# A change to a kernel

A Trainium2 kernel in raw Bass. Each change is traced through the code before it is run; then its result is given, and at the end why.

## The inputs

From the reference program:

~~~python
kernel_name = 'mk_prb_d2_jaxref_r8_e3fe69'
~~~

The reference program's inputs, by name, type and shape:

~~~text
L0_attn_x: float32 [8, 512, 128]
L0_attn_Wqkv: float32 [384, 128]
L0_attn_bqkv: float32 [384]
L0_attn_gq: float32 [128]
L0_attn_gk: float32 [128]
L0_attn_Wout: float32 [128, 128]
L0_attn_bout: float32 [128]
L0_attn_gout: float32 [128]
L0_ffn_weight: float32 [128, 128]
L0_ffn_bias: float32 [128]
L1_attn_key: float32 [256, 2, 128]
L1_attn_value: float32 [256, 2, 128]
L1_attn_mag_q: float32 []
L1_attn_dir_q: float32 [128, 128]
L1_attn_A_q: float32 [8, 128]
L1_attn_B_q: float32 [128, 8]
L1_attn_bias_q: float32 [128]
L1_attn_mag_v: float32 []
L1_attn_dir_v: float32 [128, 128]
L1_attn_A_v: float32 [8, 128]
L1_attn_B_v: float32 [128, 8]
L1_attn_bias_v: float32 [128]
L1_attn_k_w: float32 [128, 128]
L1_attn_k_b: float32 [128]
L1_attn_out_w: float32 [128, 128]
L1_attn_out_b: float32 [128]
L1_ffn_w_gate: float32 [16, 128]
L1_ffn_w1_e: float32 [16, 64, 128]
L1_ffn_w3_e: float32 [16, 64, 128]
L1_ffn_w2_e: float32 [16, 128, 64]
L1_ffn_w1_s: float32 [128, 128]
L1_ffn_w3_s: float32 [128, 128]
L1_ffn_w2_s: float32 [128, 128]
~~~

## The kernel

This version passes the check below. Parts that the changes do not touch are left out, as marked.

~~~python
from contextlib import ExitStack
import numpy as np
import concourse.bass as bass
from concourse import mybir
ALU = mybir.AluOpType
ACT = mybir.ActivationFunctionType
AX_X = mybir.AxisListType.X
F32 = mybir.dt.float32
F32R = mybir.dt.float32r
I32 = mybir.dt.int32
P = 128
NB, L, D = 8, 512, 128
NJ = L // P
NT = NB * NJ
H, HD = 16, 8
# ... lines 16 to 19 left out
NE, EF = 16, 64
NG, EG = 4, NE // 4
TOPG, TOPK = 2, 4
NH = NT // 2
NPAIR = 6
NS = NE * EF // P + 1
FW = NS * P
QKV = 3 * D
QKVG = QKV + NE
# ... lines 29 to 33 left out
SCALE = HD ** -0.5
NSLOT = 2 * NJ
TH = NB // 2
# ... lines 37 to 40 left out
def build(nc, d, out):
    with ExitStack() as ctx:
        def sb(name, shape, dt=F32):
            return ctx.enter_context(nc.sbuf_tensor(name, shape, dt))
        early = ctx.enter_context(ExitStack())
        def sba(name, shape, dt=F32):
            return early.enter_context(nc.sbuf_tensor(name, shape, dt))
        def bank(name):
            return ctx.enter_context(nc.psum_tensor(name, [P, 512], F32))
        def sem(name):
            return ctx.enter_context(nc.semaphore(name))
        def bc(ap, axis, n):
            ap = ap.unsqueeze(axis)
            shape = list(ap.shape)
            shape[axis] = n
            return ap.to_broadcast(shape)
        def f32(ap):
            return ap.bitcast(F32)
# ... lines 59 to 62 left out
        x = sb("x", [P, NB, NJ, D])
        ident = sb("ident", [P, P])
        qkv2 = sb("qkv2", [P, NB, NJ, QKVG])
        xT_hi = sb("xT_hi", [P, NB, NJ, P], F32R)
        xT_lo = sb("xT_lo", [P, NB, NJ, P], F32R)
        w1_hi = sb("w1_hi", [P, FW], F32R)
        w1_lo = sb("w1_lo", [P, FW], F32R)
        w3_hi = sb("w3_hi", [P, FW], F32R)
        w3_lo = sb("w3_lo", [P, FW], F32R)
        w2 = sb("w2", [P, NS, D])
        wout2 = sb("wout2", [P, D])
        bout2 = sb("bout2", [P, 1])
        tri = sb("tri", [P, NG, NG])
# ... lines 76 to 88 stand in the diff
        wout = sba("wout", [P, D])
        wd = sba("wd", [P, D])
        wdT = sba("wdT", [P, D])
# ... lines 92 to 97 stand in the diff
        bias2 = sba("bias2", [P, NBIAS], F32R)
        bias_qkv = bias2[:, 0:QKV]
        bias_out = bias2[:, QKV:QKV + D]
        bias_ffn = bias2[:, QKV + D:QKV + 2 * D]
        bias_l1 = bias2[:, QKV + 2 * D:NBIAS]
# ... lines 103 to 108 left out
        vu_n = sba("vu_n", [P, 4, 2])
        w_l1 = sba("w_l1", [P, QKVG])
        wl1_hi = sba("wl1_hi", [P, QKVG], F32R)
        wl1_lo = sba("wl1_lo", [P, QKVG], F32R)
# ... lines 113 to 117 left out
        sq_dump = sba("sq_dump", [P, NJ, D])
        xn2 = sba("xn2", [P, NJ, D])
        amax = sba("amax", [P, 3, NJ * NBLK])
# ... lines 121 to 136 stand in the diff
        def tiles(b):
            return b[:, :].rearrange("p (j f) -> p j f", j=NJ)
        ld_x = [sem(f"ld_x{n}") for n in range(3)]
# ... lines 140 to 148 left out
        ld_sel = sem("ld_sel")
        ld_tri = sem("ld_tri")
        waited = {nc.sync.engine: sem("waited_sp"), nc.gpsimd.engine: sem("waited_pool")}
# ... lines 152 to 168 left out
        w1_hi_ready = sem("w1_hi_ready")
        w1_ready = sem("w1_ready")
        w3_hi_ready = sem("w3_hi_ready")
        w3_ready = sem("w3_ready")
# ... lines 173 to 177 left out
        LNV, RSQ = 2, 5
# ... lines 179 to 190 left out
        qkv_rope = sem("qkv_rope")
        rope_sum = sem("rope_sum")
# ... lines 193 to 210 left out
        xn2T_hi = sem("xn2T_hi")
        xn2T_lo = sem("xn2T_lo")
        xT_kept = sem("xT_kept")
# ... lines 214 to 238 stand in the diff
        attT = sb("attT", [P, TH, P])
        yT = sb("yT", [P, TH, P])
        fin = sb("fin", [P, 2, TH, D])
# ... lines 242 to 253 stand in the diff
        combT_ps = sem("combT_ps")
        combT_ready = sem("combT_ready")
        sel_zeroed = sem("sel_zeroed")
        g_ps = sem("g_ps")
        u_ps = sem("u_ps")
        c_ps = sem("c_ps")
        sg_ready = sem("sg_ready")
# ... lines 261 to 268 left out
        p_ready = sem("p_ready")
        pv_prod = sem("pv_prod")
        pv_red = sem("pv_red")
# ... lines 272 to 276 left out
        fin_ready = sem("fin_ready")
        fin_free = sem("fin_free")
        xTs_free = sem("xTs_free")
        stored = sem("stored")
        STEPS = NB + 4
# ... lines 282 to 285 left out
        def run(i, k, part):
            c = chunk(i, k)
            if c is not None:
                part(c)
# ... lines 290 to 298 left out
        def l1_bank(c, j):
            if isinstance(c, int) and c >= LAST_L1:
                return (Q2, Q0, Q1)[(NJ * (c - LAST_L1) + j) % 3]
            return Q2
        def pipeline(eng, step, last_step=None):
            for i in range(STEPS - 1):
                step(i)
            (last_step or step)(STEPS - 1)
        def at(i, n):
            return isinstance(i, int) and i == n
        def after_first(i):
            return not isinstance(i, int) or i > 0
        def before_last(i):
            return not isinstance(i, int) or i < STEPS - 1
        def upto(c):
# ... lines 314 to 329 stand in the diff
            eng.sem_inc(waited[eng.engine], 1)
        block = ctx.enter_context(nc.Block())
        @block.sync
        def _(sp):
            xv = d["x"].rearrange("b (j p) f -> p b j f", p=P)
            sp.dma_start(x[:, 0], xv[:, 0]).then_inc(ld_x[0], 16)
            sp.dma_start(wqkv[:, :], d["wqkvT"]).then_inc(ld_w0, 16)
            sp.dma_start(rope_c[:, :, 0, :], d["c_cos"]).then_inc(ld_rope, 16)
            sp.dma_start(x[:, 1], xv[:, 1]).then_inc(ld_x[1], 16)
            sp.wait_ge(ld_w0, 48)
            sp.dma_start(x[:, 2:NB], xv[:, 2:NB]).then_inc(ld_x[2], 16)
            sp.dma_start(wraw[:, 0:FW - P], d["w1T"]).then_inc(ld_w1, 16)
            sp.dma_start(wraw[:, FW - P:FW], d["w1sT"]).then_inc(ld_w1, 16)
            sp.dma_start(w2[:, 0:NS - 1, :], d["w2T"].rearrange("(s p) h -> p s h", p=P)).then_inc(ld_w2, 16)
            sp.dma_start(w2[:, NS - 1, :], d["w2sT"]).then_inc(ld_w2, 16)
            sp.dma_start(wout2[:, :], d["wout2T"]).then_inc(ld_w2, 16)
            sp.dma_start(bout2[:, :], d["bout2"].rearrange("(p a) -> p a", a=1)).then_inc(ld_w2, 16)
            sp.dma_start(tri[:, :, :], d["c_tri"]).then_inc(ld_tri, 16)
            sp.sem_inc(xTs_free, 1)
            sp.sem_inc(fin_free, 2)
            for b in range(NB):
                sp.wait_ge(xn2T_hi, b + 1)
                settle(sp)
                sp.dma_start(f32(xT_hi[:, b]), f32(xTs_hi[:, :, :])).then_inc(xT_kept, 16)
                sp.wait_ge(xn2T_lo, b + 1)
                settle(sp)
                sp.dma_start(f32(xT_lo[:, b]), f32(xTs_lo[:, :, :])).then_inc(xT_kept, 16)
                sp.wait_ge(xT_kept, 32 * b + 32)
                sp.sem_inc(xTs_free, 1)
            ov = out.rearrange("b (j p) f -> p b j f", p=P)
# ... lines 360 to 375 stand in the diff
            act.dma_start(wd[:, :], d["w_ffn"]).then_inc(ld_w0, 16)
            act.dma_start(b_sel[:, :], d["c_bsel"]).then_inc(ld_const, 16)
            act.dma_start(ident[:, :], d["c_ident"]).then_inc(ld_const, 16)
# ... lines 379 to 381 left out
            act.dma_start(headmask[:, D:D + H], d["c_headsel"]).then_inc(ld_const, 16)
            def evac(dst, src, wait, free, signal, count=1):
# ... lines 384 to 386 left out
                act.activation(dst, src, ACT.Copy).then_inc(signal, count)
            def weights_l0():
                act.wait_ge(ld_bias, 16 * 4)
                act.wait_ge(ld_const, 64)
                act.activation(b_hi.bitcast(F32R), b_raw, ACT.Copy, scale=b_sel[:, 0:1]).then_inc(b_hi_ready, 1)
# ... lines 392 to 397 left out
            def vu_norm():
                act.wait_ge(vu_norm_ps, 1)
                act.activation(vu_n[:, 0, :], T1[:, 0:2], ACT.Sqrt).then_inc(vu_root, 1)
            def high_part(dst, src, *ready):
                act.wait_ge(*ready[:2])
                act.activation(dst, src, ACT.Copy).then_inc(ready[2], 1)
# ... lines 404 to 412 left out
            def load_w3():
                act.wait_ge(w1_ready, 1)
                act.dma_start(wraw[:, 0:FW - P], d["w3T"]).then_inc(ld_w3, 16)
                act.dma_start(wraw[:, FW - P:FW], d["w3sT"]).then_inc(ld_w3, 16)
            def normalise_tiles(dst, src, k, which):
                for j in which:
                    a = act.activation(dst[:, j, :], src[:, j, :], ACT.Identity, bias=shift[:, k, j:j + 1],
                                       scale=root[:, 4, k * NJ + j:k * NJ + j + 1])
# ... lines 421 to 424 left out
            def xn2_tiles(half):
                return lambda c: normalise_tiles(xn2, x[:, c], 1, (2 * half, 2 * half + 1)).then_inc(xn2_ready, 1)
# ... lines 427 to 430 left out
            def qfT_evac(c):
                act.wait_ge(qfT_ps, c + 1)
                act.activation(qfT[:, :, :], tiles(T1), ACT.Relu).then_inc(qfT_ready, 1)
# ... lines 434 to 437 left out
            def qkv_tile(j):
                def part(c):
                    q = QB[j % 2]
                    act.wait_ge(qkv_rope, NJ * c + j + 1)
# ... lines 442 to 446 left out
                    act.activation(v_ext[:, j, 0:D], q[:, 2 * D:QKV], ACT.Copy).then_inc(qkv_act, 1)
# ... lines 448 to 453 left out
                a.then_inc(out_sq, 1)
            def l1_tile(j):
# ... lines 456 to 466 stand in the diff
                    act.wait_ge(rsqrt_step, RSQ * i)
                run(i, 1, xn_tiles)
# ... lines 469 to 476 left out
                run(i, 4, xn2T_hi_evac)
                run(i, 2, attnT_evac)
# ... lines 479 to 484 stand in the diff
                run(i, 2, out_squares)
                run(i, 4, l1_tile(1))
                run_end(i, 4, l1_tile(2))
                run_end(i, 4, l1_tile(3))
                if at(i, 1):
# ... lines 490 to 501 stand in the diff
                act.activation(root[:, 1, :], root[:, 0, :], ACT.Sqrt).then_inc(rooted, 1)
                l1_tile(0)(NB - 2)
                l1_tile(1)(NB - 2)
                act.wait_ge(rsqrt_step, RSQ * i)
                xn2_tiles(0)(NB - 1)
                xn2_tiles(1)(NB - 1)
# ... lines 508 to 514 stand in the diff
            pipeline(act, step, last_step)
            sigmoid(1)
# ... lines 517 to 523 stand in the diff
                for s in range(NS):
                    act.wait_ge(g_ps, NS * n + s + 1)
                    if s >= 2:
# ... lines 527 to 537 stand in the diff
            def yT_evac(n):
                if isinstance(n, int) and n == 0:
                    return
                act.wait_ge(y_ps, NS * n)
                act.activation(yT[:, :, :], tiles(VK), ACT.Identity, bias=bout2[:, 0:1]).then_inc(yT_ready, 1)
            act.wait_ge(ld_w2, 64)
            slots(act, slot)
            yT_evac(NSLOT)
        @block.gpsimd
        def _(pool):
            pool.memset(ones_raw[:, :], 1.0).then_inc(ones_set, 1)
            pool.memset(v_ext[:, :, D:D + H], 1.0).then_inc(ones_set, 1)
            pool.memset(f32(bias2[:, :]), 0.0).then_inc(bias_zeroed, 1)
            at = 0
            for name, w in (("bqkv", QKV), ("bout", D), ("bffn", D)):
                pool.dma_start(b_raw[:, at:at + w], d[name].partition_broadcast(2)).then_inc(ld_bias, 16)
                at += w
            pool.dma_start(b_raw[:, at:at + QKVG], d["bl1"].partition_broadcast(2)).then_inc(ld_bias, 16)
# ... lines 556 to 567 left out
            pool.dma_start(w_l1[:, QKV:QKVG], d["w_gateT"]).then_inc(ld_dora, 16)
# ... lines 569 to 573 left out
            def mx_round(c):
                pool.wait_ge(mx_m, 2 * c + 2)
                pool.tensor_tensor(mxy[:, :, :], mxy[:, :, :], mxm[:, :, :], ALU.add).then_inc(mx_q, 1)
                pool.wait_ge(mx_q, 2 * c + 1)
                pool.tensor_tensor(mxy[:, :, :], mxy[:, :, :], mxm[:, :, :], ALU.subtract).then_inc(mx_q, 1)
                pool.wait_ge(mx_q, 2 * c + 2)
                after(pool, xdT_ps, c)
                pool.tensor_tensor(blocks(xd), blocks(mxy), bc(amax[:, 1, :], 2, MXB), ALU.mult)\
                    .then_inc(xd_ready, 1)
            def rope_add(c):
                pool.wait_ge(qkv_rope, NJ * c + NJ)
                after(pool, feat_ready, c)
                after(pool, qfT_ps, c)
                pool.tensor_tensor(rope_ab[:, :, :, :].rearrange("p j n f -> p j (n f)"), rope_a[:, :, :],
                                   rope_b[:, :, :], ALU.add).then_inc(rope_sum, 1)
            def residual(c):
# ... lines 590 to 598 stand in the diff
            def product_qk(n, t, j, half):
                after(pool, qk_red, TH * n + t - 1)
                settle(pool)
                pool.tensor_tensor(prod_qk[:, t % 2], bc(qkv2[:, TH * half + t, j, 0:D], 1, NB),
                                   qkv2[:, :, j, D:2 * D], ALU.mult).then_inc(qk_prod, 1)
            def products_pv(n, j):
                pool.wait_ge(p_ready, n + 1)
                for t in range(TH):
                    u = TH * n + t
                    after(pool, pv_red, u - 1)
# ... lines 609 to 625 stand in the diff
                heads = lambda a: a[:, :, :].rearrange("p t (h e) -> p t h e", e=HD)
# ... lines 627 to 633 stand in the diff
                next_qk(0)
# ... lines 635 to 642 stand in the diff
            def transposes(bank_, src, n=NJ, rows=P, signal=None):
                for j in range(n):
                    t = pe.transpose(bank_[0:rows, j * P:(j + 1) * P], src(j), ident[:, :])
                t.then_inc(signal, 1)
            def mm(o, lhsT, rhs, start, stop):
                return pe.matmul(o, lhsT, rhs, start=start, stop=stop)
# ... lines 649 to 660 left out
            def vu_norm():
                pe.wait_ge(vu_sq_ready, 1)
                mm(T1[:, 0:2], ones_raw[:, :], vu_ss[:, :], True, True).then_inc(vu_norm_ps, 1)
# ... lines 664 to 672 left out
            def qf_transposes(c):
                pe.wait_ge(rope_sum, c + 1)
# ... lines 675 to 688 left out
            def qkv_tile(j):
                def part(c):
# ... lines 691 to 695 left out
                    mm(q[:, 0:QKV], xnT[:, j, :], wqkv[:, :], False, True).then_inc(qkv_ps, 1)
# ... lines 697 to 726 left out
            def l1_tile(j):
                def part(c):
# ... lines 729 to 733 left out
                    if isinstance(c, int) and c >= LAST_L1:
                        pe.wait_ge(l1_kept, max(NJ * c + j - 2, NJ * LAST_L1))
                        pe.wait_ge(qkv_act, NT)
                    elif j > 0:
                        pe.wait_ge(l1_kept, NJ * c + j)
# ... lines 739 to 741 left out
                    mm(q[:, 0:QKVG], xTs_lo[:, j, :], wl1_hi[:, :], False, True).then_inc(l1_ps, 1)
                return part
            def step(i):
# ... lines 745 to 763 left out
                if at(i, 1):
                    weights_l1()
                if at(i, 2):
                    vu_norm()
            weights_l0()
            pipeline(pe, step)
# ... lines 770 to 784 stand in the diff
                pe.wait_ge(hid_ready, NS * n + s + 1)
                if s == 0:
                    after(pe, yT_ready, n)
                mm(VK[:, :], w2[:, s, :], hid[:, s % 3, :], s == 0, s == NS - 1).then_inc(y_ps, 1)
            def down_two_before(n, s):
                if s >= 2:
                    down(n, s - 2)
                elif not (isinstance(n, int) and n == 0):
                    if s == 1:
                        attention_projection(n - 1)
                    down(n - 1, NS - 2 + s)
            def attention_transposes(n):
                pe.wait_ge(att_ready, n + 1)
                after(pe, fin_ready, n)
                transposes(Q2, lambda t: att[:, t, :], signal=attT_ps)
            def attention_projection(n):
                pe.wait_ge(attT_ready, n + 1)
                mm(VK[:, :], wout2[:, :], attT[:, :, :].rearrange("p t f -> p (t f)"), False, False)
            def output_transposes(n):
                if isinstance(n, int) and n == 0:
# ... lines 805 to 807 left out
                transposes(Q2, lambda t: yT[:, t, :], signal=yback_ps)
            def slot(n, j, half):
# ... lines 810 to 836 stand in the diff
            for s in range(2):
                down_two_before(NSLOT, s)
            output_transposes(NSLOT)
        @block.vector
        def _(dve):
            V = nc.vector
            def stats(k, signal):
                def part(c):
                    if k == 0 and isinstance(c, int):
# ... lines 846 to 852 left out
            def ln_values(i):
# ... lines 854 to 860 left out
                V.tensor_scalar(root[:, 0, 0:2 * NJ].rearrange("p (n j) -> p n j", j=NJ), mv[:, :, :, 1], LN_EPS,
                                None, ALU.add).then_inc(ln_value, 1)
# ... lines 863 to 867 left out
            def rsqrt(i):
                at = RSQ * (i - 1)
                dve.wait_ge(rooted, i)
                V.reciprocal(root[:, 2, :], root[:, 1, :]).then_inc(rsqrt_step, 1)
                dve.wait_ge(rsqrt_step, at + 1)
                V.tensor_tensor(root[:, 3, :], root[:, 2, :], root[:, 2, :], ALU.mult).then_inc(rsqrt_step, 1)
                dve.wait_ge(rsqrt_step, at + 2)
                V.scalar_tensor_tensor(root[:, 3, :], root[:, 3, :], -0.5, root[:, 0, :], ALU.mult, ALU.mult)\
                    .then_inc(rsqrt_step, 1)
                dve.wait_ge(rsqrt_step, at + 3)
                V.scalar_tensor_tensor(root[:, 4, :], root[:, 3, :], 1.5, root[:, 2, :], ALU.add, ALU.mult)\
                    .then_inc(rsqrt_step, 1)
                dve.wait_ge(rsqrt_step, at + 4)
                V.scalar_tensor_tensor(shift[:, :, :], mv[:, :, :, 0], -1.0,
                                       root[:, 4, 0:2 * NJ].rearrange("p (n j) -> p n j", j=NJ),
                                       ALU.mult, ALU.mult).then_inc(rsqrt_step, 1)
            def weights_l0():
                k = [1]
                def done(ins):
                    ins.then_inc(w_step, 1)
                    k[0] += 1
                    dve.wait_ge(w_step, k[0])
# ... lines 890 to 901 left out
                V.tensor_tensor(wb, grp(m2), bc(wmx_s[:, 0, :], 2, MXB), ALU.mult).then_inc(wd_ready, 1)
# ... lines 903 to 922 left out
            def vu_sum():
                dve.wait_ge(vu_ps, 1)
                dve.wait_ge(ld_dora, 160)
                for n in range(2):
                    V.tensor_tensor(w_l1[:, 2 * n * D:(2 * n + 1) * D], dir2[:, n, :], ND0[:, n * D:(n + 1) * D],
                                    ALU.add).then_inc(vu_ready, 1)
            def vu_scaled(k):
                dve.wait_ge(vu_root, 1)
                V.tensor_scalar(vu_n[:, 1, :], vu_n[:, 0, :], 1e-8, None, ALU.add).then_inc(w_step, 1)
                dve.wait_ge(w_step, k + 1)
                V.reciprocal(vu_n[:, 2, :], vu_n[:, 1, :]).then_inc(w_step, 1)
                dve.wait_ge(w_step, k + 2)
                V.tensor_tensor(vu_n[:, 3, :], vu_n[:, 2, :], mag2[:, :], ALU.mult).then_inc(w_step, 1)
# ... lines 936 to 940 left out
            def low_part(dst, src, hi, hi_ready, ready):
                dve.wait_ge(hi_ready, 1)
                V.tensor_tensor(dst, src, f32(hi), ALU.subtract).then_inc(ready, 1)
# ... lines 944 to 972 left out
            def rope_tile(j):
                def part(c):
# ... lines 975 to 978 left out
                    V.tensor_tensor(pairs_of(rope_b[:, j, :]), pairs_of(q[:, 0:2 * D])[:, :, ::-1],
                                    pairs_of(rope_s[:, j].rearrange("p n f -> p (n f)")), ALU.mult)\
                        .then_inc(qkv_rope, 1)
# ... lines 982 to 984 left out
            def features(c):
                dve.wait_ge(rope_sum, c + 1)
# ... lines 987 to 989 left out
            def head_blocks(c):
                dve.wait_ge(vk_ps, c + 1)
                V.tensor_tensor(vk_bd[:, :], VK[:, 0:D + H], headmask[:, :], ALU.mult).then_inc(vk_ready, 1)
            def attention(c):
                dve.wait_ge(num_ps, c + 1)
                V.scalar_tensor_tensor(den[:, 0], bc(qk_norms(1)[:, :, 0], 2, H), DEN_EPS,
                                       VK[:, 256:256 + NJ * H].rearrange("p (j h) -> p j h", h=H),
                                       ALU.mult, ALU.add).then_inc(den_step, 1)
# ... lines 998 to 1010 left out
            def plus_ffn(c):
                dve.wait_ge(proj_scaled, c + 1)
                dve.wait_ge(ffn_ps, c + 1)
                V.tensor_tensor(l0_sum[:, :, :], l0_sum[:, :, :], tiles(ND1), ALU.add).then_inc(l0_ready, 1)
            def xn2T_lo_part(c):
                dve.wait_ge(xn2T_hi, c + 1)
                V.tensor_tensor(xTs_lo[:, :, :], tiles(T1), f32(xTs_hi[:, :, :]), ALU.subtract)\
                    .then_inc(xn2T_lo, 1)
            def step(i):
                if at(i, 0):
                    return
                rsqrt(i)
                if at(i, 1):
# ... lines 1024 to 1030 stand in the diff
                    vu_scaled(k_l0)
                run(i, 1, mx_maxima)
                run(i, 1, mx_scales)
                if at(i, 4):
                    dve.wait_ge(wl1_scaled, 1)
# ... lines 1036 to 1043 stand in the diff
                run(i, 2, attention)
                run(i, 4, xn2T_lo_part)
                run(i, 1, rope_tile(2))
                run(i, 1, rope_tile(3))
                run(i, 0, stats(0, stats1_ready))
                run(i, 3, stats(1, stats2_ready))
                if before_last(i):
                    ln_values(i)
# ... lines 1052 to 1070 stand in the diff
                dve.wait_ge(pv_prod, u + 1)
                if t == 0:
                    after(dve, attT_ps, n)
                V.tensor_reduce(att[:, t], prod_pv[:, t % 2], AX_X, ALU.add)\
                    .then_inc(pv_red, 1)
# ... lines 1076 to 1082 stand in the diff
                V.reciprocal(psum_p[:, 1], psum_p[:, 0]).then_inc(p_sum, 1)
            r_done = [0]
            def done(ins):
# ... lines 1086 to 1136 stand in the diff
                if s < NS - 1:
                    dve.wait_ge(sg_ready, NS * n + s + 1)
                    dve.wait_ge(c_ps, (NS - 1) * n + s + 1)
                    V.tensor_tensor(sgc[:, k, :], CB[k][:, :], sg[:, k, :], ALU.mult)\
                        .then_inc(sgc_ready, 1)
            def hidden(n, s, k):
                if s < NS - 1:
                    dve.wait_ge(sgc_ready, (NS - 1) * n + s + 1)
                else:
                    dve.wait_ge(sg_ready, NS * n + s + 1)
                dve.wait_ge(u_ps, NS * n + s + 1)
                after(dve, y_ps, NS * n + s - 2)
# ... lines 1149 to 1182 stand in the diff
    angle = np.outer(np.arange(L, dtype=f), inv_freq).astype(f).astype(np.float64)
    lay = lambda a: np.ascontiguousarray(np.tile(a, (1, H)).reshape(NJ, P, D).transpose(1, 0, 2)).astype(f)
    cos = np.repeat(np.cos(angle), 2, axis=1)
    sin = np.stack([-np.sin(angle), np.sin(angle)], axis=-1).reshape(L, HD)
    hs = np.kron(np.eye(H), np.ones((HD, 1))).astype(f)
    hm = np.kron(np.eye(H), np.ones((HD, HD))).astype(f)
    sel = np.zeros((2 * NE, NS - 1, P), f)
    for r in range(2 * NE):
        e = r % NE
        sel[r, e * EF // P, (e * EF) % P:(e * EF) % P + EF] = 1.0
    tri = np.broadcast_to(np.tril(np.ones((NG, NG), f), -1), (P, NG, NG))
# ... lines 1194 to 1226 left out
~~~

## The check

Each version is built for the chip and then run in the instruction-level simulator with its race detector on. The run must end, and the outputs must be finite and agree with the reference within bounds. A version can fail by a data race, a semaphore race, a deadlock, NaN or inf, wrong values, a read of memory that it has not written, or a refusal by the build. The simulator fills memory that was never written with NaN and refuses most reads of bytes that still belong to an earlier tile. The race detector takes semaphore waits and drains, with what follows from them, as order. Queue order serves between TensorE's matmuls and transposes, except in the row-tile case below; on another engine it does not order a compute instruction's write after an earlier compute instruction's read, whatever the distance. It also counts as data races, when nothing orders them, two engines on one PSUM bank and 32-partition quadrant, reads included; two matmuls from different row tiles of one tiling mode into one bank and quadrant; and two Pool instructions in which different Q7 cores both read or both write the same 16 partitions, the cores being counted from each operand's start partition. A wait on an engine's compute instruction covers its earlier compute instructions. Most reads of SBUF or PSUM bytes last written under another tensor's name are refused, padding included.

## Change 1, to the kernel above

~~~diff
--- before.py
+++ after.py
@@ -76,13 +76,15 @@
         wraw = sb("wraw", [P, FW])
         rope_c = sba("rope_c", [P, NJ, 2, D])
         rope_s = sba("rope_s", [P, NJ, 2, D])
-        wqkv = sba("wqkv", [P, QKV])
         rope_a = sba("rope_a", [P, NJ, 2 * D])
         rope_b = sba("rope_b", [P, NJ, 2 * D])
+        wqkv = sba("wqkv", [P, QKV])
         xn = sba("xn", [P, NJ, D])
         xnT = sba("xnT", [P, NJ, P])
         mxy = sba("mxy", [P, NJ, D])
         mxm = sba("mxm", [P, NJ, D])
+        rope_ab = sba("rope_ab", [P, NJ, 2, D])
+        kf = sba("kf", [P, NJ, D])
         g_qk = sba("g_qk", [P, 2, D])
         g_out = sba("g_out", [P, D])
         headmask = sba("headmask", [P, D + H])
@@ -92,6 +94,8 @@
         wmx_s = sba("wmx_s", [P, 2, NBLK])
         ones_raw = sba("ones_raw", [P, P])
         ones2 = sba("ones2", [P, P], F32R)
+        xTs_hi = sba("xTs_hi", [P, NJ, P], F32R)
+        xTs_lo = sba("xTs_lo", [P, NJ, P], F32R)
         wmx, b_raw, b_hi = (qkv2[:, b].rearrange("p j f -> p (j f)") for b in range(NB - 3, NB))
         b_raw, b_hi = (t[0:2, 0:NBIAS] for t in (b_raw, b_hi))
         b_sel = sba("b_sel", [2, 2])
@@ -121,16 +125,12 @@
         xd = sba("xd", [P, NJ, D])
         xdT = sba("xdT", [P, NJ, P])
         v_ext = sba("v_ext", [P, NJ, D + H])
-        rope_ab = sba("rope_ab", [P, NJ, 2, D])
-        kf = sba("kf", [P, NJ, D])
         qfT = sba("qfT", [P, NJ, P])
         vk_bd = sba("vk_bd", [P, D + H])
         den = sba("den", [P, 2, NJ, H])
         attn = sba("attn", [P, NJ, D])
         attnT = sba("attnT", [P, NJ, P])
         l0_sum = sba("l0_sum", [P, NJ, D])
-        xTs_hi = sba("xTs_hi", [P, NJ, P], F32R)
-        xTs_lo = sba("xTs_lo", [P, NJ, P], F32R)
         T0, T1, Q0, Q1, VK, ND0, ND1, Q2 = (
             bank(n) for n in ("T0", "T1", "Q0", "Q1", "VK", "ND0", "ND1", "Q2"))
         QB = (Q0, Q1)
@@ -214,25 +214,22 @@
         l1_ps = sem("l1_ps")
         l1_kept = sem("l1_kept")
         early.close()
-        routing = ctx.enter_context(ExitStack())
-        def sbr(name, shape, dt=F32):
-            return routing.enter_context(nc.sbuf_tensor(name, shape, dt))
-        sc = sbr("sc", [P, NT, NE])
-        pairs = sbr("pairs", [P, NH * NG, NPAIR])
-        gs = sbr("gs", [P, NH * NG])
-        cmp_gt = sbr("cmp_gt", [P, NH, NG, NG])
-        cmp_eq = sbr("cmp_eq", [P, NH, NG, NG])
-        rank = sbr("rank", [P, NH * NG])
-        allowed = sbr("allowed", [P, NH * NG])
-        minus1 = sbr("minus1", [P, NH * NG])
-        sa = sbr("sa", [P, NH, NE])
-        masked = sbr("masked", [P, NH, NE])
-        top = sbr("top", [P, NH, 8])
-        chosen = sbr("chosen", [P, NH, NE])
-        wsel = sbr("wsel", [P, NH, NE])
-        wsum = sbr("wsum", [P, 3, NH])
-        comb2 = sbr("comb2", [P, NT, 2 * NE])
-        routing.close()
+        sel = sb("sel", [P, NJ, NS - 1, P], F32R)
+        sc = sb("sc", [P, NT, NE])
+        pairs = sb("pairs", [P, NH * NG, NPAIR])
+        gs = sb("gs", [P, NH * NG])
+        cmp_gt = sb("cmp_gt", [P, NH, NG, NG])
+        cmp_eq = sb("cmp_eq", [P, NH, NG, NG])
+        rank = sb("rank", [P, NH * NG])
+        allowed = sb("allowed", [P, NH * NG])
+        minus1 = sb("minus1", [P, NH * NG])
+        sa = sb("sa", [P, NH, NE])
+        masked = sb("masked", [P, NH, NE])
+        top = sb("top", [P, NH, 8])
+        chosen = sb("chosen", [P, NH, NE])
+        wsel = sb("wsel", [P, NH, NE])
+        wsum = sb("wsum", [P, 3, NH])
+        comb2 = wraw[:, 0:NT * 2 * NE].rearrange("p (t e) -> p t e", e=2 * NE)
         prod_pv = sb("prod_pv", [P, 2, D, NB])
         psum_p = sb("psum_p", [P, 2, TH, H])
         att = sb("att", [P, TH, D])
@@ -242,12 +239,11 @@
         sg = sb("sg", [P, 2, 512])
         sgc = sb("sgc", [P, 2, 512])
         hid = sb("hid", [P, 3, 512])
-        sel = sb("sel", [P, NJ, NS - 1, P], F32R)
         combT = sb("combT", [P, NB, P], F32R)
         prod_qk = sb("prod_qk", [P, 2, NB, D])
-        scr = sb("scr", [P, 2, TH, NB, H])
+        scr = sb("scr", [P, 2, TH, H, NB])
         smax = sb("smax", [P, TH, H])
-        prob = sb("prob", [P, TH, NB, H])
+        prob = sb("prob", [P, TH, H, NB])
         r_sig = sem("r_sig")
         r_step = sem("r_step")
         comb2_ready = sem("comb2_ready")
@@ -314,16 +310,12 @@
             return min(c, NB) if isinstance(c, int) else c
         def slots(eng, slot):
             for n in range(NSLOT):
-                slot(n, n // 2, n % 2)
-        COMB_SLICE = 3
-        def comb_bank(h):
-            return (T0, Q2)[h]
-        def side(half, s):
-            return (half + s) % 2
-        def follow(n, j, half):
-            if isinstance(n, int) and n == NSLOT - 1:
-                return None
-            return (j, 1) if half == 0 else (j + 1, 0)
+                slot(n, n % NJ, n // NJ)
+        COMB_SLOT, COMB_SLICE = NJ - 1, 6
+        def side(n, s):
+            return (n + s) % 2
+        def follow(n):
+            return None if n == NSLOT - 1 else ((n + 1) % NJ, (n + 1) // NJ)
         def blocks(t):
             return t[:, :, :].rearrange("p j (g f) -> p (j g) f", f=MXB)
         def settle(eng):
@@ -360,16 +352,16 @@
             def slot(n, j, half):
                 sp.wait_ge(fin_ready, n + 1)
                 settle(sp)
-                sp.dma_start(ov[:, TH * half:TH * half + TH, j, :], fin[:, half]).then_inc(stored, 16)
+                sp.dma_start(ov[:, TH * half:TH * half + TH, j, :], fin[:, n % 2]).then_inc(stored, 16)
                 sp.wait_ge(stored, 16 * n + 16)
                 sp.sem_inc(fin_free, 1)
             slots(sp, slot)
         def exp_of(act):
-            def run(n, half):
+            def run(n):
                 act.wait_ge(s_sub, n + 1)
                 after(act, pv_prod, TH * n)
                 after(act, p_sum, 2 * n)
-                act.activation(prob[:, :, :, :], scr[:, half], ACT.Exp, scale=SCALE).then_inc(p_ready, 1)
+                act.activation(prob[:, :, :, :], scr[:, n % 2], ACT.Exp, scale=SCALE).then_inc(p_ready, 1)
             return run
         @block.scalar
         def _(act):
@@ -456,11 +448,19 @@
                 def part(c):
                     evac(qkv2[:, c, j, :], l1_bank(c, j)[:, 0:QKVG], (l1_ps, NJ * c + j + 1), [], l1_kept)
                 return part
+            def sigmoid(h):
+                act.wait_ge(l1_kept, NH * (h + 1))
+                b = slice(TH * h, TH * h + TH)
+                act.activation(sc[:, NH * h:NH * h + NH, :],
+                               qkv2[:, b, :, QKV:QKVG].rearrange("p b j e -> p (b j) e"),
+                               ACT.Sigmoid).then_inc(r_sig, 1)
             def step(i):
                 if after_first(i):
                     act.wait_ge(ln_value, LNV * i)
                     act.wait_ge(rms_value, i)
                     act.activation(root[:, 1, :], root[:, 0, :], ACT.Sqrt).then_inc(rooted, 1)
+                if at(i, STEPS - 2):
+                    sigmoid(0)
                 run_next(i, 5, l1_tile(2))
                 weights_of_step(i)
                 if after_first(i):
@@ -479,6 +479,7 @@
                 run(i, 1, qkv_tile(2))
                 if isinstance(i, int) and i == STEPS - 2:
                     high_part(w3_hi[:, :], wraw[:, :], ld_w3, 32, w3_hi_ready)
+                    act.activation(vu_n[:, 0, :], vu_n[:, 0, :], ACT.Sqrt)
                     return
                 run(i, 4, l1_tile(0))
                 run(i, 1, qkv_tile(3))
@@ -490,12 +491,6 @@
                     evac(wdT[:, :], ND1[:, 0:P], (wdT_ps, 1), [], wdT_ready)
                 if at(i, STEPS - 3):
                     load_w3()
-            def sigmoid(h):
-                act.wait_ge(l1_kept, NH * (h + 1))
-                b = slice(TH * h, TH * h + TH)
-                act.activation(sc[:, NH * h:NH * h + NH, :],
-                               qkv2[:, b, :, QKV:QKVG].rearrange("p b j e -> p (b j) e"),
-                               ACT.Sigmoid).then_inc(r_sig, 1)
             def last_step(i):
                 act.wait_ge(ln_value, LNV * i)
                 act.wait_ge(rms_value, i)
@@ -508,7 +503,6 @@
                 l1_tile(2)(NB - 2)
                 l1_tile(3)(NB - 2)
                 xn2T_hi_evac(NB - 1)
-                sigmoid(0)
                 for j in range(NJ):
                     l1_tile(j)(NB - 1)
             weights_l0()
@@ -517,7 +511,7 @@
             exp_done = exp_of(act)
             def combT_evac(h):
                 act.wait_ge(combT_ps, h + 1)
-                act.activation(combT[:, TH * h:TH * h + TH, :], tiles(comb_bank(h)), ACT.Copy)\
+                act.activation(combT[:, TH * h:TH * h + TH, :], tiles(Q2), ACT.Copy)\
                     .then_inc(combT_ready, 1)
             combT_evac(0)
             def slot(n, j, half):
@@ -527,11 +521,12 @@
                         act.wait_ge(sgc_ready, (NS - 1) * n + s - 1)
                     else:
                         after(act, hid_ready, NS * n + s - 1)
-                    act.activation(sg[:, side(half, s), :], QB[side(half, s)][:, :], ACT.Silu).then_inc(sg_ready, 1)
+                    act.activation(sg[:, side(n, s), :], QB[side(n, s)][:, :], ACT.Silu).then_inc(sg_ready, 1)
                     if s == 1:
-                        exp_done(n, half)
                         yT_evac(n)
-                    if at(n, 0) and s == COMB_SLICE:
+                    if s == (4 if n == 0 else 2):
+                        exp_done(n)
+                    if n == COMB_SLOT and s == COMB_SLICE:
                         combT_evac(1)
                     if s == 8:
                         evac(attT[:, :, :], tiles(Q2), (attT_ps, n + 1), [], attT_ready)
@@ -590,9 +585,24 @@
                 pool.wait_ge(l0_ready, c + 1)
                 settle(pool)
                 pool.tensor_tensor(x[:, c], x[:, c], l0_sum[:, :, :], ALU.add).then_inc(x1_ready, 1)
+            def low_part(dst, src, hi, hi_ready, ready):
+                pool.wait_ge(hi_ready, 1)
+                pool.tensor_tensor(dst, src, f32(hi), ALU.subtract).then_inc(ready, 1)
+            def sel_padded():
+                pool.wait_ge(qkv_rope, NT)
+                pool.wait_ge(rope_sum, NB)
+                pool.memset(f32(sel[:, :, :, :]), 0.0).then_inc(sel_zeroed, 1)
+                pool.wait_ge(sel_zeroed, 1)
+                for j in range(NJ):
+                    pool.dma_start(sel[2 * NE * j:2 * NE * (j + 1), j], d["c_sel"]).then_inc(ld_sel, 16)
             def step(i):
                 run(i, 1, mx_over_scale)
                 run(i, 3, residual)
+                if i == STEPS - 3:
+                    low_part(w1_lo[:, :], wraw[:, :], w1_hi[:, :], w1_hi_ready, w1_ready)
+                    sel_padded()
+                if i == STEPS - 2:
+                    low_part(w3_lo[:, :], wraw[:, :], w3_hi[:, :], w3_hi_ready, w3_ready)
                 run(i, 1, mx_round)
                 run(i, 1, rope_add)
             pipeline(pool, step)
@@ -609,17 +619,12 @@
                     settle(pool)
                     pool.tensor_tensor(
                         prod_pv[:, t % 2].rearrange("p (h e) b -> p b h e", e=HD),
-                        bc(prob[:, t], 3, HD),
+                        bc(prob[:, t].rearrange("p h b -> p b h"), 3, HD),
                         qkv2[:, :, j, 2 * D:QKV].rearrange("p b (h e) -> p b h e", e=HD),
                         ALU.mult).then_inc(pv_prod, 1)
             pool.wait_ge(l1_kept, NT)
-            pool.memset(f32(sel[:, :, :, :]), 0.0).then_inc(sel_zeroed, 1)
-            pool.wait_ge(sel_zeroed, 1)
-            for j in range(NJ):
-                pool.dma_start(sel[2 * NE * j:2 * NE * (j + 1), j], d["c_sel"]).then_inc(ld_sel, 16)
             for t in range(TH):
                 product_qk(0, t, 0, 0)
-            pool.wait_ge(comb2_ready, 2)
             def normalise(n):
                 pool.wait_ge(p_sum, 2 * n + 2)
                 pool.wait_ge(pv_red, TH * n + TH)
@@ -627,7 +632,7 @@
                 pool.tensor_tensor(heads(att), heads(att), bc(psum_p[:, 1], 3, HD), ALU.mult)\
                     .then_inc(att_ready, 1)
             def slot(n, j, half):
-                nxt = follow(n, j, half)
+                nxt = follow(n)
                 def next_qk(t):
                     if nxt is not None:
                         product_qk(n + 1, t, *nxt)
@@ -635,8 +640,8 @@
                 next_qk(1)
                 products_pv(n, j)
                 next_qk(2)
+                normalise(n)
                 next_qk(3)
-                normalise(n)
             slots(pool, slot)
         @block.tensor
         def _(pe):
@@ -770,15 +775,12 @@
             pe.wait_ge(xn2T_lo, NB)
             def comb_transposes(h):
                 pe.wait_ge(comb2_ready, h + 1)
-                transposes(comb_bank(h), lambda t: comb2[:, NJ * (TH * h + t):NJ * (TH * h + t + 1), :]
+                transposes(Q2, lambda t: comb2[:, NJ * (TH * h + t):NJ * (TH * h + t + 1), :]
                            .rearrange("p j e -> p (j e)"), signal=combT_ps)
-            comb_transposes(0)
-            pe.wait_ge(combT_ready, 1)
-            pe.wait_ge(ld_sel, 16 * NJ)
+            pe.wait_ge(l1_kept, NT)
             pe.wait_ge(w1_ready, 1)
             pe.wait_ge(w3_ready, 1)
             pe.wait_ge(ld_w2, 64)
-            pe.wait_ge(xT_kept, 32 * NB)
             UB = (T0, T1)
             CB = (ND0, ND1)
             def down(n, s):
@@ -810,27 +812,35 @@
                 hi = xT_hi[:, TH * half:TH * half + TH, j, :]
                 lo = xT_lo[:, TH * half:TH * half + TH, j, :]
                 cT = combT[:, TH * half:TH * half + TH, :]
+                if j == 0:
+                    pe.wait_ge(xT_kept, 32 * TH * (half + 1))
                 for s in range(NS):
                     w = slice(s * P, (s + 1) * P)
                     after(pe, sg_ready, NS * n + s - 1)
-                    g = QB[side(half, s)]
+                    g = QB[side(n, s)]
                     mm(g[:, :], w1_hi[:, w], hi, True, False)
                     mm(g[:, :], w1_hi[:, w], lo, False, False)
                     mm(g[:, :], w1_lo[:, w], hi, False, True).then_inc(g_ps, 1)
+                    if n == 0 and s == 0:
+                        comb_transposes(0)
                     after(pe, hid_ready, NS * n + s - 1)
-                    u = UB[side(half, s)]
+                    u = UB[side(n, s)]
                     mm(u[:, :], w3_hi[:, w], hi, True, False)
                     mm(u[:, :], w3_hi[:, w], lo, False, False)
                     mm(u[:, :], w3_lo[:, w], hi, False, True).then_inc(u_ps, 1)
+                    if n == 0 and s == 0:
+                        pe.wait_ge(combT_ready, 1)
+                        pe.wait_ge(ld_sel, 16 * NJ)
                     if s < NS - 1:
-                        mm(CB[side(half, s)][:, :], sel[:, j, s, :], cT, True, True).then_inc(c_ps, 1)
+                        mm(CB[side(n, s)][:, :], sel[:, j, s, :], cT, True, True).then_inc(c_ps, 1)
                     down_two_before(n, s)
-                    if at(n, 0) and s == COMB_SLICE:
+                    if n == COMB_SLOT and s == COMB_SLICE:
+                        pe.wait_ge(fin_ready, n)
                         comb_transposes(1)
                     if s == 3:
                         output_transposes(n)
                     if s == NS - 1:
-                        if at(n, 0):
+                        if n == COMB_SLOT:
                             pe.wait_ge(combT_ready, 2)
                         attention_transposes(n)
             slots(pe, slot)
@@ -1024,7 +1034,8 @@
                     rope_table(1)
                     rope_table(0)
                 if at(i, STEPS - 1):
-                    low_part(w3_lo[:, :], wraw[:, :], w3_hi[:, :], w3_hi_ready, w3_ready)
+                    route_allowed(0)
+                    route_top(0)
                 run(i, 3, projection_scaled)
                 run(i, 2, features)
                 if at(i, 3):
@@ -1036,8 +1047,9 @@
                     low_part(wl1_lo[:, :], w_l1[:, :], wl1_hi[:, :], wl1_hi_ready, wl1_ready)
                 run(i, 2, head_blocks)
                 run(i, 3, plus_ffn)
-                if at(i, STEPS - 3):
-                    low_part(w1_lo[:, :], wraw[:, :], w1_hi[:, :], w1_hi_ready, w1_ready)
+                if at(i, STEPS - 2):
+                    route_pairs(0)
+                    route_ranks(0)
                 run(i, 1, rope_tile(0))
                 run(i, 1, rope_tile(1))
                 run(i, 1, mx_magic)
@@ -1052,19 +1064,19 @@
                     rms_values(i)
                 if at(i, 1):
                     vu_sum()
-            def scores(n, t, half):
+            def scores(n, t):
                 u = TH * n + t
                 dve.wait_ge(qk_prod, u + 1)
                 if t == 0:
                     after(dve, p_ready, n - 1)
-                V.tensor_reduce(scr[:, half, t], prod_qk[:, t % 2].rearrange("p b (h e) -> p b h e", e=HD), AX_X,
+                V.tensor_reduce(scr[:, n % 2, t].rearrange("p h b -> p b h"), prod_qk[:, t % 2].rearrange("p b (h e) -> p b h e", e=HD), AX_X,
                                 ALU.add).then_inc(qk_red, 1)
-            def less_max(n, half):
+            def less_max(n):
                 dve.wait_ge(qk_red, TH * n + TH)
-                V.tensor_reduce(smax[:, :, :], scr[:, half].rearrange("p t b h -> p t h b"), AX_X, ALU.max)\
+                V.tensor_reduce(smax[:, :, :], scr[:, n % 2], AX_X, ALU.max)\
                     .then_inc(s_max, 1)
                 dve.wait_ge(s_max, n + 1)
-                V.tensor_tensor(scr[:, half], scr[:, half], bc(smax[:, :, :], 2, NB), ALU.subtract)\
+                V.tensor_tensor(scr[:, n % 2], scr[:, n % 2], bc(smax[:, :, :], 3, NB), ALU.subtract)\
                     .then_inc(s_sub, 1)
             def values(n, t):
                 u = TH * n + t
@@ -1076,7 +1088,7 @@
             def sum_of_p(n):
                 dve.wait_ge(p_ready, n + 1)
                 after(dve, att_ready, n)
-                V.tensor_reduce(psum_p[:, 0], prob[:, :, :, :].rearrange("p t b h -> p t h b"), AX_X, ALU.add)\
+                V.tensor_reduce(psum_p[:, 0], prob[:, :, :, :], AX_X, ALU.add)\
                     .then_inc(p_sum, 1)
             def over_sum(n):
                 dve.wait_ge(p_sum, 2 * n + 1)
@@ -1086,51 +1098,61 @@
                 ins.then_inc(r_step, 1)
                 r_done[0] += 1
                 dve.wait_ge(r_step, r_done[0])
-            def route(h):
-                tiles_of = slice(NH * h, NH * h + NH)
+            def tiles_of(h):
+                return slice(NH * h, NH * h + NH)
+            def by_group(a):
+                return a.rearrange("p t (g e) -> p (t g) e", e=EG)
+            def flat(a):
+                return a[:, :, :, :].rearrange("p t g f -> p t (g f)")
+            def route_pairs(h):
                 dve.wait_ge(r_sig, h + 1)
                 dve.wait_ge(ld_tri, 16)
-                s4 = sc[:, tiles_of, :].rearrange("p t (g e) -> p (t g) e", e=EG)
+                s4 = by_group(sc[:, tiles_of(h), :])
                 V.tensor_tensor(pairs[:, :, 0:3], s4[:, :, 0:3], s4[:, :, 1:4], ALU.add)
                 V.tensor_tensor(pairs[:, :, 3:5], s4[:, :, 0:2], s4[:, :, 2:4], ALU.add)
                 done(V.tensor_tensor(pairs[:, :, 5:6], s4[:, :, 0:1], s4[:, :, 3:4], ALU.add))
                 done(V.tensor_reduce(gs[:, :], pairs[:, :, :], AX_X, ALU.max))
+            def route_ranks(h):
                 gv = gs[:, :].rearrange("p (t g) -> p t g", g=NG)
                 V.tensor_tensor(cmp_gt[:, :, :, :], bc(gv, 2, NG), bc(gv, 3, NG), ALU.is_gt)
                 done(V.tensor_tensor(cmp_eq[:, :, :, :], bc(gv, 2, NG), bc(gv, 3, NG), ALU.is_equal))
-                flat = lambda a: a[:, :, :, :].rearrange("p t g f -> p t (g f)")
                 done(V.tensor_tensor(flat(cmp_eq), flat(cmp_eq),
                                      bc(tri[:, :, :].rearrange("p g f -> p (g f)"), 1, NH), ALU.mult))
                 done(V.tensor_tensor(flat(cmp_gt), flat(cmp_gt), flat(cmp_eq), ALU.add))
+            def route_allowed(h):
                 done(V.tensor_reduce(rank[:, :], cmp_gt[:, :, :, :].rearrange("p t g f -> p (t g) f"), AX_X, ALU.add))
                 done(V.tensor_scalar(allowed[:, :], rank[:, :], float(TOPG), None, ALU.is_lt))
                 V.tensor_scalar(minus1[:, :], allowed[:, :], -1.0, None, ALU.add)
-                by_group = lambda a: a[:, :, :].rearrange("p t (g e) -> p (t g) e", e=EG)
-                done(V.tensor_tensor(by_group(sa), s4, bc(allowed[:, :], 2, EG), ALU.mult))
-                done(V.tensor_tensor(by_group(masked), by_group(sa), bc(minus1[:, :], 2, EG), ALU.add))
+                done(V.tensor_tensor(by_group(sa[:, :, :]), by_group(sc[:, tiles_of(h), :]), bc(allowed[:, :], 2, EG),
+                                     ALU.mult))
+                done(V.tensor_tensor(by_group(masked[:, :, :]), by_group(sa[:, :, :]), bc(minus1[:, :], 2, EG),
+                                     ALU.add))
+            def route_top(h):
                 for t in range(NH):
                     m = V.max(top[:, t, :], masked[:, t, :])
                 done(m)
                 done(V.memset(top[:, :, TOPK:8], -1.0))
+            def route_chosen(h):
                 for t in range(NH):
                     m = V.match_replace(chosen[:, t, :], top[:, t, :], masked[:, t, :], MARK)
                 done(m)
+            def route_weights(h):
                 done(V.tensor_scalar(chosen[:, :, :], chosen[:, :, :], MARK, None, ALU.is_equal))
                 done(V.tensor_tensor(wsel[:, :, :], chosen[:, :, :], sa[:, :, :], ALU.mult))
                 done(V.tensor_reduce(wsum[:, 0, :], wsel[:, :, :], AX_X, ALU.add))
                 done(V.tensor_scalar(wsum[:, 1, :], wsum[:, 0, :], ROUTE_EPS, None, ALU.add))
+            def route_parts(h):
                 done(V.reciprocal(wsum[:, 2, :], wsum[:, 1, :]))
                 done(V.tensor_tensor(wsel[:, :, :], wsel[:, :, :], bc(wsum[:, 2, :], 2, NE), ALU.mult))
-                done(V.tensor_copy(comb2[:, tiles_of, 0:NE].bitcast(F32R), wsel[:, :, :]))
-                V.tensor_tensor(comb2[:, tiles_of, NE:2 * NE].bitcast(F32R), wsel[:, :, :], comb2[:, tiles_of, 0:NE], ALU.subtract)\
-                    .then_inc(comb2_ready, 1)
+                if h == 0:
+                    dve.wait_ge(w3_ready, 1)
+                done(V.tensor_copy(comb2[:, tiles_of(h), 0:NE].bitcast(F32R), wsel[:, :, :]))
+                V.tensor_tensor(comb2[:, tiles_of(h), NE:2 * NE].bitcast(F32R), wsel[:, :, :],
+                                comb2[:, tiles_of(h), 0:NE], ALU.subtract).then_inc(comb2_ready, 1)
             pipeline(dve, step)
-            route(0)
-            scores(0, 0, 0)
-            scores(0, 1, 0)
-            route(1)
-            scores(0, 2, 0)
-            scores(0, 3, 0)
+            route_chosen(0)
+            route_weights(0)
+            route_parts(0)
             UB = (T0, T1)
             CB = (ND0, ND1)
             def weighted(n, s, k):
@@ -1149,34 +1171,69 @@
                 src = sgc if s < NS - 1 else sg
                 V.tensor_tensor(hid[:, s % 3, :], UB[k][:, :], src[:, k, :], ALU.mult)\
                     .then_inc(hid_ready, 1)
-            def residual(n, j, half):
+            def residual(n):
+                j, half = n % NJ, n // NJ
                 dve.wait_ge(yback_ps, n + 1)
                 dve.wait_ge(fin_free, n + 1)
-                V.tensor_tensor(fin[:, half], x[:, TH * half:TH * half + TH, j, :], tiles(Q2), ALU.add)\
+                V.tensor_tensor(fin[:, n % 2], x[:, TH * half:TH * half + TH, j, :], tiles(Q2), ALU.add)\
                     .then_inc(fin_ready, 1)
+            def route_later(n, s):
+                if (n, s) == (0, 5):
+                    route_pairs(1)
+                if (n, s) == (0, 7):
+                    route_ranks(1)
+                if (n, s) == (1, 4):
+                    route_allowed(1)
+                if (n, s) == (1, 8):
+                    route_top(1)
+                if (n, s) == (2, 4):
+                    route_chosen(1)
+                if (n, s) == (2, 8):
+                    route_weights(1)
+                if (n, s) == (3, 1):
+                    route_parts(1)
+            def first_slot(s):
+                if s < TH:
+                    scores(0, s)
+                if s == TH:
+                    less_max(0)
+                if s == 6:
+                    sum_of_p(0)
+                    scores(1, 0)
+                if s == 8:
+                    scores(1, 1)
+                    over_sum(0)
+                    dve.wait_ge(xT_kept, 32 * NB)
+                    for t in range(TH):
+                        values(0, t)
+            def later_slot(n, s):
+                more = follow(n) is not None
+                if s < 2:
+                    scores(n, 2 + s)
+                if s == 2:
+                    less_max(n)
+                if s == 3:
+                    sum_of_p(n)
+                    if more:
+                        scores(n + 1, 0)
+                if s == 4:
+                    residual(n - 1)
+                    over_sum(n)
+                if s == 5 and more:
+                    scores(n + 1, 1)
+                if s >= NS - TH:
+                    values(n, s - (NS - TH))
             def slot(n, j, half):
-                first = isinstance(n, int) and n == 0
-                nxt = follow(n, j, half)
-                before = (n - 1, j, 0) if half else (n - 1, j - 1, 1)
                 for s in range(NS):
-                    if s == 2:
-                        if nxt is not None:
-                            scores(n + 1, 1, nxt[1])
-                        sum_of_p(n)
-                    weighted(n, s, side(half, s))
-                    if s == 0:
-                        less_max(n, half)
-                    if s in (1, 7, 8) and nxt is not None:
-                        scores(n + 1, {1: 0, 7: 2, 8: 3}[s], nxt[1])
-                    if s == 3:
-                        over_sum(n)
-                    if 3 <= s < 3 + TH:
-                        values(n, s - 3)
-                    if s == 4 and not first:
-                        residual(*before)
-                    hidden(n, s, side(half, s))
+                    weighted(n, s, side(n, s))
+                    if n == 0:
+                        first_slot(s)
+                    else:
+                        later_slot(n, s)
+                    route_later(n, s)
+                    hidden(n, s, side(n, s))
             slots(dve, slot)
-            residual(NSLOT - 1, NJ - 1, 1)
+            residual(NSLOT - 1)
 def constants():
     f = np.float32
     inv_freq = (1.0 / f(10000.0) ** (np.arange(0, HD, 2, dtype=f) / f(HD))).astype(f)
~~~

### Trace

1. Diff in order.
 - Early buffers reordered: `wqkv`, `rope_ab`, `kf`, `xTs_hi`, `xTs_lo`.
 - After `early.close()`: `sel` comes first, the routing buffers become permanent, `comb2` becomes a view of `wraw`, and `scr`/`prob` go from (b,h) to (h,b).
 - Slot order becomes j = n % 4, half = n // 4; `side`, `follow`, `fin[:, n % 2]` and `scr[:, n % 2]` follow.
 - ACT: `sigmoid(0)` moves to step 10; an extra Sqrt on `vu_n`; exp at s = 4 or 2; `combT_evac` through Q2.
 - Pool: low parts of w1 and w3, and `sel_padded`.
 - PE: comb transposes inside slots 0 and 3; waits on `xT_kept`, `ld_sel`, `combT_ready` move.
 - DVE: routing is split over steps 10 and 11 and over the slots; the slot schedule is new.

2. Layout. NS = 9, FW = 1152, NT = 32, NH = 16. Early bytes: rope_c 0–4096, rope_s –8192, rope_a –12288, rope_b –16384, wqkv –17920, xn –19968, xnT –22016, mxy –24064, mxm –26112, rope_ab –30208, kf –32256, then g_qk, g_out, headmask to 34368, wout/wd/wdT to 35904, wmx_s, ones_raw, ones2 to at least 36928, then xTs_hi and xTs_lo, 4096 together. Late: sel 0–16384, sc –18432, pairs –19968, gs –20224, cmp_gt –21248, cmp_eq –22272, rank/allowed/minus1 –23040, sa –24064, masked –25088, top –25600, chosen –26624, wsel –27648, wsum –27840, prod_pv –36032, psum_p –36544, att –38592, attT –40640, yT –42688, fin –46784, sg –50880, sgc –54976, hid –61120, combT –65216, prod_qk –73408, scr –77504, smax –77760, prob –79808.

3. Space. Permanent: x 16384, ident 512, qkv2 51200, xT 32768, w1/w3 18432, w2 4608, wout2 512, bout2 and tri about 96, wraw 4608, i.e. 129120. With 79808 that is 208928 bytes, against 224 − 16 = 208 KiB = 212992 in the Trainium skill's SBUF page. It fits by about 3,900; the few left-out lines near there are not shown.

4. Does the `sel` memset at Pool step 9 hit live rope data? It covers exactly rope_c, rope_s, rope_a, rope_b. `pool.wait_ge(qkv_rope, NT)` covers every DVE rope product, `pool.wait_ge(rope_sum, NB)` the Pool's own last reads. The DMAs follow `sel_zeroed`. Closed.

5. `sigmoid(0)` at step 10 writes sc bytes 16384–17408, inside wqkv. The last wqkv matmul is chunk 7 at step 8; DVE rope waited for it and ACT `qkv_tile` waits `qkv_rope`. Its input needs `l1_kept` 16, made by ACT itself for chunks 0–3. Closed.

6. DVE step 10: pairs over xn, cmp over xnT and 256 bytes of mxy. Is Pool still reading mxy? `plus_ffn(7)` runs just before and waits `ffn_ps` 8, which needs PE's use of xd, made by Pool's last read of mxy. xn and xnT readers lie behind `qkv_ps` and the same chain. Step 11 writes sa, masked, top over mxy/mxm, later still. chosen and wsel fall on rope_ab, whose readers finished by step 9. Closed.

7. Extra Sqrt, in place on `vu_n`: written by ACT in `vu_norm`, read by DVE in `vu_scaled`, and later `rsqrt_step` waits order that read before step 10. No late tensor over it is written by then. Closed.

8. Pool low parts: `w1_hi_ready` follows ACT's read of the loaded wraw; `load_w3` waits `w1_ready`, so Pool's read precedes the reload. At step 10 `w3_hi_ready` depends only on `ld_w3` and ACT. Operands are SBUF at partition 0, so legal on Pool. `comb2` overwrites wraw after `dve.wait_ge(w3_ready, 1)`. Closed.

9. xTs against the attention buffers. psum_p ends at 36544, below xTs_hi. att overlaps xTs_hi, and `dve.wait_ge(xT_kept, 32 * NB)` precedes `values(0, t)`. attT follows `attT_ps`, hence att. yT's first write waits `y_ps` 9, issued after `attention_projection(0)`, which waited `attT_ready`. PE reads half 0 after `xT_kept` 128, and SP waits 32b + 32 before the next b, so the first 128 belong to b = 0..3. At n = 4 it waits 256. Closed.

10. Slot 0. PE: `l1_kept` 32, g into Q0, `comb2_ready` 1, Q2 transposes, u into T0. ACT `combT_evac(0)` stands before its slots, so PE's `combT_ready` 1 is met. DVE scores 0–3 at s = 0–3, `less_max` at s = 4 after `sg_ready` 5; ACT gives that silu, then exp. At s = 6 `scores(1, 0)` needs `qk_prod` 5, which Pool issues after `qk_red` 3. At s = 8 `scores(1, 1)` needs 6; Pool then does products_pv, next_qk(2) (`qk_red` 5), normalise, next_qk(3) (`qk_red` 6). PE's `att_ready` 1 needs values, which precede `hidden(0, 8)`. No cycle.

11. Middle slot n. scores(n, 2), (n, 3) use products from slot n − 1. `less_max` at s = 2 follows the silu of s = 2, and exp precedes silu 3. `residual(n-1)` at s = 4 needs `yback_ps` n, sent by PE at s = 3 after yT from ACT at s = 1. values 0–3 at s = 5–8. fin[n % 2] waits `fin_free` n + 1, i.e. n − 1 stores, so store n − 2 is out. Last: `residual(7)` takes j = 3, half = 1, matching SP.

12. Q2 in slot 3: s = 3 output transposes, DVE residual(2) makes `fin_ready` 3, PE waits 3 at s = 6, `comb2_ready` 2 came at (3, 1); ACT evacuates after silu 6, which PE does not need first; s = 8 waits `combT_ready` 2. The second half is first used at slot 4. Closed.

13. Routing buffer reuse: each last read ends in `done`, except wsel and comb2 in `route_parts(0)`. `route_weights(1)` at (2, 8) writes wsel, and DVE has waited `c_ps` from PE, which waited `comb2_ready` 1. Closed.

14. Layout of scr/prob: reduce output [p,b,h] through the rearranged view, max over b, smax broadcast on axis 3, prob rearranged back for the product. Shapes agree. `side` has the parity of 9n + s, so banks still alternate.

15. Forecast: no fault met. The riskiest new access is att over xTs_hi, closed by `dve.wait_ge(xT_kept, 32 * NB)`; the thin margin of space is the main residue. A pass is expected.

Verdict before the run: it passes the check (chance of passing: 80 in 100).

### Result

The version passed the check. It also gave the right result on a Trainium2 chip.

## Why change 1 passed

A near version failed with a data race:

~~~text
RaceCondition: Single-core race (core 0)
WRITE(att) without proper synchronization with prior op READ(xTs_hi) that updates xT_kept to 240, but this WRITE only waited on xT_kept >= 224. The prior op is SDMA packets on HWDGE queue of SP (qSPDynamicHW) engines 0,1,2,3,4,5,6,7,8,9,10,11,12,13,14,15 (#25 on engine 0).
Prior Instruction I-125 :  SP DMACopy out=[dt.float32@xT_hi_set+3584:[[4096, 128], [1, 512]]] in=[dt.float32@xTs_hi_set:[[512, 128], [1, 512]]] queue=qSPDynamicHW mode=Copy oob_is_err=True cce_op=AluOpType.bypass single_packet=False ant_dge_precooked=False  update:S[xT_kept]+=16
[cut]
~~~

From that version to this one:

~~~diff
--- before.py
+++ after.py
@@ -1204,4 +1204,5 @@
                     scores(1, 1)
                     over_sum(0)
+                    dve.wait_ge(xT_kept, 32 * NB)
                     for t in range(TH):
                         values(0, t)
~~~

The easiest place to break is the reuse of early memory. By the printed shapes `att` takes bytes 36544 to 38592 of the late region. `xTs_hi` starts at 36928 plus the bytes of `wmx_s`, whose `NBLK` is not printed, and the message, a write of `att` against a read of `xTs_hi`, shows that the two overlap. SP still reads `xTs_hi` by DMA into `xT_hi[:, b]`. The old code held TensorE with `pe.wait_ge(xT_kept, 32 * NB)` before any slot. The change removes that wait and lets slot 0 start at 128, because `pe.wait_ge(xT_kept, 32 * TH * (half + 1))` asks only for the first four chunks. Nothing else in slot 0 waits for the last copies.

The line that keeps it right is `dve.wait_ge(xT_kept, 32 * NB)`, a wait for 256 just before `values(0, t)` writes `att`. The near version lacks only that line. Its message names a write of `att` against the DMA read of `xTs_hi` that brings `xT_kept` to 240: chunk 7's high copy, 32 * 7 + 16. The write had waited only for 224, the end of chunk 6.

The rule comes from the code and the message. The Trainium skill's DMA page agrees that the full count of the completion semaphore shows a DMA is done. Later, `attT` follows `att` through `attT_ps`. No run of the near version on a chip is shown.

The trace in hindsight. The forecast was right. Step 9 decided it: it found `att` over `xTs_hi` and closed it with the line that the near version lacks. Step 6 is false in part: "chosen and wsel fall on rope_ab"; `chosen` covers 25600 to 26624, and its first 512 bytes lie on `mxm`, which ends at 26112. The outcome is unchanged, since step 6 had already ordered Pool's `mxy` work through `ffn_ps`. The other sums recount, 129120 + 79808 = 208928 among them. Steps 3, 6 and 7 rested partly on left-out lines (padding, the users of `xd`, the place of `vu_n`). The pass settles the space margin and slot order's freedom from deadlock.

To carry over. When a change relaxes an early all-done wait so that work starts sooner, list each buffer that shares bytes with a DMA source still being read, and find the wait for the DMA's full count before the first write.
